# A change to a kernel

A Trainium2 kernel in Tile for eight cores. Each change is traced through the code before it is run; then its result is given, and at the end why.

## The inputs

From the reference program:

~~~python
kernel_name = 'mk_decoder_postln_d1_seqx_r4_6a3bc6'
~~~

The reference program's inputs, by name, type and shape, before any split over the cores:

~~~text
x: bfloat16 [64, 128, 256]
ctx_1024: bfloat16 [64, 128, 256]
L0_attn_Wq: bfloat16 [256, 256]
L0_attn_Wk: bfloat16 [256, 256]
L0_attn_Wv: bfloat16 [256, 256]
L0_attn_Wf: bfloat16 [256, 256]
L0_attn_bf: bfloat16 [256]
L0_attn_Wg: bfloat16 [256, 256]
L0_attn_Wout: bfloat16 [256, 256]
L0_attn_gamma: bfloat16 [256]
L0_attn_beta: bfloat16 [256]
L0_xattn_Wq: bfloat16 [256, 256]
L0_xattn_bq: bfloat16 [256]
L0_xattn_Wk: bfloat16 [256, 256]
L0_xattn_bk: bfloat16 [256]
L0_xattn_Wv: bfloat16 [256, 256]
L0_xattn_bv: bfloat16 [256]
L0_xattn_Wo: bfloat16 [256, 256]
L0_xattn_bo: bfloat16 [256]
L0_ffn_w_gate: bfloat16 [768, 256]
L0_ffn_w_up: bfloat16 [768, 256]
L0_ffn_w_down: bfloat16 [256, 768]
~~~

## The kernel

This version passes the check below. Parts that the changes do not touch are left out, as marked.

~~~python
from contextlib import ExitStack
import numpy as np
import ml_dtypes
import concourse.bass as bass
import concourse.tile as tile
from concourse import mybir
from concourse.replica_groups import CoreAddress, get_dma_mask_from_physical, logical_to_physical_core_id
BF = mybir.dt.bfloat16
F32 = mybir.dt.float32
I16 = mybir.dt.int16
U16 = mybir.dt.uint16
AF = mybir.ActivationFunctionType
ALU = mybir.AluOpType
AX = mybir.AxisListType
ALLC = [list(range(8))]
MAGIC = 12582912.0
STARTS = (0, 4, 8, 12)
CORES = ("core_a", "core_b", "hbm")
def input_shard_spec():
    return {
        "x": (CORES, None, None),
        "ctx_1024": (CORES, None, None),
        "L0_ffn_w_gate": (CORES, None),
        "L0_ffn_w_up": (CORES, None),
        "L0_ffn_w_down": (CORES, None),
    }
def _consts():
    r = np.arange(128)
    ident = np.eye(128, dtype=np.float32)
    chunk = r // 64
    ref = chunk * 64 + 31
    R, T = r[:, None], r[None, :]
    same = chunk[:, None] == chunk[None, :]
    mf = np.where(same & (R > ref[None, :]) & (R <= T), -1.0, 0.0) + np.where(
        same & (R > T) & (R <= ref[None, :]), 1.0, 0.0)
    s = np.arange(64)[None, :]
    ms = np.where((R > s) & (R <= 95), -1.0, 0.0)
    bd = (R // 16 == T // 16).astype(np.float32)
    caus = ((R % 64) <= np.arange(64)[None, :]).astype(np.float32)
    ones = np.ones((128, 256), np.float32)
    c = np.concatenate([ident, mf, ms, bd, caus, ones], axis=1)
    me = ((r // 16) % 2 == 0).astype(np.float32)
    f = np.stack([me, 1 - me, me * 0.25, (1 - me) * 0.25], axis=1).astype(np.float32)
    f = np.concatenate([f, ident], axis=1).astype(np.float32)
    return c.astype(ml_dtypes.bfloat16), f
def kernel(tc, ins, outs):
    nc = tc.nc
    V, S, G, PE, SY = nc.vector, nc.scalar, nc.gpsimd, nc.tensor, nc.sync
# ... lines 49 to 52 left out
    with (
        tc.tile_pool(name="const", bufs=1) as cp,
        tc.tile_pool(name="big", bufs=1) as bp,
        tc.tile_pool(name="st", bufs=4) as st,
        tc.tile_pool(name="mm", bufs=4, space=bass.MemoryType.PSUM) as pmm,
        tc.tile_pool(name="sc", bufs=2, space=bass.MemoryType.PSUM) as psc,
        ExitStack() as pa,
        ExitStack() as pf,
    ):
        ba = pa.enter_context(tc.tile_pool(name="ba", bufs=1))
        wk = pa.enter_context(tc.tile_pool(name="wk", bufs=4))
        CB = cp.tile([128, 768], BF, name="CB")
        SY.dma_start(out=CB[:], in_=cb_d[:, :])
        CF = cp.tile([128, 132], F32, name="CF")
        SY.dma_start(out=CF[:], in_=cf_d[:, :])
        ident = CB[:, 0:128]
        MF = CB[:, 128:256]
        MS = CB[:, 256:320]
        BD = CB[:, 320:448]
        CAUS = CB[:, 448:512]
        ones = CB[:, 512:768]
        identf = CF[:, 4:132]
        x_nat = ba.tile([128, 8, 256], BF, name="x_nat")
        c_nat = ba.tile([128, 8, 256], BF, name="c_nat")
        xr = ins["x"][:, :, :].rearrange("b s d -> s b d")
        cr = ins["ctx_1024"][:, :, :].rearrange("b s d -> s b d")
        def load_w(eng, key):
            t = cp.tile([128, 2, 256], BF, name=key)
            eng.dma_start(out=t[:], in_=ins[key][:, :].rearrange("(k p) o -> p k o", p=128))
            return t
        def load_row(key):
            t = cp.tile([1, 256], BF, name=key + "_r")
            SY.dma_start(out=t[:], in_=ins[key][:].rearrange("(o d) -> o d", o=1))
            return t
        def load_col(key):
            t = cp.tile([128, 2], BF, name=key + "_c")
            with nc.allow_non_contiguous_dma(reason="tiny"):
                SY.dma_start(out=t[:], in_=ins[key][:].rearrange("(k p) -> p k", p=128))
            return t
        SY.dma_start(out=x_nat[:, 0:4, :], in_=xr[:, 0:4, :])
        Wg = load_w(S, "L0_attn_Wg")
        Wvf = cp.tile([128, 2, 512], BF, name="Wvf")
        S.dma_start(out=Wvf[:, :, 256:512], in_=ins["L0_attn_Wf"][:, :].rearrange("(k p) o -> p k o", p=128))
        SY.dma_start(out=x_nat[:, 4:8, :], in_=xr[:, 4:8, :])
        bf_r = load_row("L0_attn_bf")
        S.dma_start(out=Wvf[:, :, 0:256], in_=ins["L0_attn_Wv"][:, :].rearrange("(k p) o -> p k o", p=128))
        Wk = load_w(S, "L0_attn_Wk")
        Wq = load_w(S, "L0_attn_Wq")
        SY.dma_start(out=c_nat[:, 0:4, :], in_=cr[:, 0:4, :])
        SY.dma_start(out=c_nat[:, 4:8, :], in_=cr[:, 4:8, :])
        wraw = {}
        for key in ("Wk", "Wv", "Wq", "Wo"):
            t = wk.tile([128, 2, 256], BF, name="wraw", bufs=4)
            SY.dma_start(out=t[:], in_=ins["L0_xattn_" + key][:, :].rearrange("(k p) o -> p k o", p=128))
            wraw[key] = t
        bk_b = load_col("L0_xattn_bk")
        gam_b = load_col("L0_attn_gamma")
        bet_b = load_col("L0_attn_beta")
        Wout = load_w(S, "L0_attn_Wout")
        wg_n = cp.tile([96, 256], BF, name="wg_n")
        wu_n = cp.tile([96, 256], BF, name="wu_n")
        wd_n = cp.tile([32, 768], BF, name="wd_n")
        SY.dma_start(out=wg_n[:], in_=ins["L0_ffn_w_gate"][:, :])
        SY.dma_start(out=wu_n[:], in_=ins["L0_ffn_w_up"][:, :])
        SY.dma_start(out=wd_n[:], in_=ins["L0_ffn_w_down"][:, :])
        bq_b = load_col("L0_xattn_bq")
        bo_r = load_row("L0_xattn_bo")
        bv_c = load_col("L0_xattn_bv")
        eps = cp.tile([128, 1], F32, name="eps")
        V.memset(eps[:], 1e-5)
        gam = cp.tile([128, 2], F32, name="gam")
        bet = cp.tile([128, 2], F32, name="bet")
        bq = cp.tile([128, 2], F32, name="bq")
        bk = cp.tile([128, 2], F32, name="bk")
        G.tensor_copy(bq[:], bq_b[:])
        G.tensor_copy(bk[:], bk_b[:])
        V.tensor_copy(gam[:], gam_b[:])
        V.tensor_copy(bet[:], bet_b[:])
        def transpose_pair(dst, src):
            ps = pmm.tile([128, 2, 2, 128], BF, name="mm")
            for b in range(2):
                for k in range(2):
                    PE.transpose(ps[:, k, b, :], src[:, b, k * 128:(k + 1) * 128], ident)
            V.tensor_copy(dst, ps[:].rearrange("p k b t -> p k (b t)"))
        lastexp = [None]
        def ln_stats(srcs):
            n = len(srcs)
            mv = st.tile([128, n, 2], F32, name="mv")
            for i, s_ in enumerate(srcs):
                b6 = st.tile([128, 6], F32, name="b6")
                V.bn_stats(b6[:], s_)
                V.bn_aggr(mv[:, i, :], b6[:])
            rs = st.tile([128, n], F32, name="rs")
            S.activation(rs[:], mv[:, :, 1], AF.Ln, bias=eps[:])
            lastexp[0] = S.activation(rs[:], rs[:], AF.Exp, scale=-0.5)
            return mv, rs
        def ln_apply(dst, src, mv, rs, i):
            V.tensor_scalar(out=dst, in0=src, scalar1=mv[:, i, 0:1], scalar2=rs[:, i:i + 1], op0=ALU.subtract, op1=ALU.mult)
        mywT = cp.tile([128, 576], BF, name="mywT")
        allw = bp.tile([128, 8, 576], BF, name="allw")
        wgu = bp.tile([128, 2, 2, 6, 8, 16], BF, name="wgu")
        def dequant(wn, P, nb, name):
            F = nb * 32
            am = st.tile([P, nb], F32, name="dq_am")
            w3 = wn[:].rearrange("p (n k) -> p n k", k=32)
            V.tensor_reduce(out=am[:], in_=w3, axis=AX.X, op=ALU.max, apply_absolute_value=True)
            sc = st.tile([P, nb], F32, name="dq_sc")
            V.tensor_scalar(out=sc[:], in0=am[:], scalar1=1.0 / 7.0, scalar2=1e-12, op0=ALU.mult, op1=ALU.max)
            rs = st.tile([P, nb], F32, name="dq_rs")
            V.reciprocal(rs[:], sc[:])
            t = wk.tile([P, nb, 32], F32, name="dq_t", bufs=1)
            G.tensor_tensor(out=t[:], in0=w3, in1=rs[:].unsqueeze(2).broadcast_to([P, nb, 32]), op=ALU.mult)
            q = wk.tile([P, nb, 32], I16, name="dq_q", bufs=1)
            V.tensor_scalar(out=q[:], in0=t[:], scalar1=7.0, scalar2=-8.0, op0=ALU.min, op1=ALU.max)
            o = wk.tile([P, nb, 32], BF, name="dq_" + name, bufs=1)
            G.tensor_tensor(out=o[:], in0=q[:], in1=sc[:].unsqueeze(2).broadcast_to([P, nb, 32]), op=ALU.mult)
            return o
        def ffn_weights():
            wgq = dequant(wg_n, 96, 8, "g")
# ... lines 172 to 175 left out
            for i, t in enumerate((wgq, wuq)):
                tf = t[:].rearrange("p n k -> p (n k)")
                for k in range(2):
                    ps = pmm.tile([128, 512], BF, name="mm")
                    PE.transpose(ps[:, 0:96], tf[:, k * 128:(k + 1) * 128], ident[0:96, 0:96])
                    V.tensor_copy(mywT[:, i * 192 + k * 96:i * 192 + (k + 1) * 96], ps[:, 0:96])
                yield
            wdp = wk.tile([32, 6, 8, 16], BF, name="wdp", bufs=1)
            G.tensor_copy(wdp[:], wdq[:].rearrange("p n k -> p (n k)").rearrange("p (r m j) -> p m r j", r=8, m=6, j=16))
            ps = pmm.tile([128, 512], BF, name="mm")
            for m in range(6):
                PE.transpose(ps[:, m * 32:(m + 1) * 32], wdp[:, m, :, :].rearrange("p r j -> p (r j)"), ident[0:32, 0:32])
            V.tensor_copy(mywT[:, 384:576], ps[:, 0:192])
            yield
            with tc.collective(replica_groups=ALLC, shared_outs=[allw[:]], sems=1) as cc:
                (recv,) = cc.sems
                inc = cc.remote_dma_broadcast_einops(allw[:], mywT[:], remote_sem=recv, repeat="R p f -> S p R f")
# ... lines 193 to 197 left out
        xT = ba.tile([128, 2, 1024], BF, name="xT")
        for p in range(4):
            transpose_pair(xT[:, :, p * 256:(p + 1) * 256], x_nat[:, 2 * p:2 * p + 2, :])
        sgT = ba.tile([128, 2, 1024], BF, name="sgT")
        for ot in range(2):
            for n in range(2):
                ps = pmm.tile([128, 512], F32, name="mm")
                for k in range(2):
                    PE.matmul(ps[:], Wg[:, k, ot * 128:(ot + 1) * 128], xT[:, k, n * 512:(n + 1) * 512], start=(k == 0), stop=(k == 1))
                silu = S.activation(sgT[:, ot, n * 512:(n + 1) * 512], ps[:], AF.Silu)
        with tc.issue_after(silu.ins):
            ld = S.preload_act_table_set("natural_log_exp_and_others")
        pa2 = ExitStack()
        pa2.enter_context(tc.issue_after(ld.ins))
        qT2 = ba.tile([128, 2, 2, 1024], BF, name="qT2")
        kT = ba.tile([128, 2, 1024], BF, name="kT")
        cT = ba.tile([128, 2, 1024], BF, name="cT")
        KT = ba.tile([128, 2, 1024], BF, name="KT")
        Vx = ba.tile([128, 8, 16, 17], BF, name="Vx")
        crow = cp.tile([1, 256], BF, name="crow")
        crow_b = cp.tile([128, 256], BF, name="crow_b")
        WT = {}
        G.memset(Vx[:, :, :, 16:17], 1.0)
        ebf = cp.tile([128, 256], F32, name="ebf")
        ps = pmm.tile([128, 512], F32, name="mm")
        PE.matmul(ps[:, 0:256], ones[0:1, 0:128], bf_r[:], start=True, stop=True)
        fu = cp.tile([128, 5], F32, name="fu")
        fe = cp.tile([128, 8], F32, name="fe")
        fv = cp.tile([128, 4, 2], F32, name="fv")
        rden = cp.tile([128, 8, 16], F32, name="rden")
        S.activation(ebf[:], ps[:, 0:256], AF.Exp, scale=-1.0, accum_out=fu[:, 4:5])
        def ctx_w():
            for key in ("Wk", "Wv", "Wq", "Wo"):
                WT[key] = cp.tile([128, 2, 256], BF, name=key + "T")
                transpose_pair(WT[key][:], wraw[key][:])
                yield
            ps = pmm.tile([128, 512], F32, name="mm")
            for k in range(2):
                PE.matmul(ps[0:1, 0:256], bv_c[:, k:k + 1], WT["Wo"][:, k, :], start=(k == 0), stop=False)
            PE.matmul(ps[0:1, 0:256], ones[0:1, 0:1], bo_r[:], start=False, stop=True)
            V.tensor_copy(crow[:], ps[0:1, 0:256])
            ps = pmm.tile([128, 512], F32, name="mm")
            PE.matmul(ps[:, 0:256], ones[0:1, 0:128], crow[:], start=True, stop=True)
            V.tensor_copy(crow_b[:], ps[:, 0:256])
        def ctx_kv(p):
            sl = slice(p * 256, (p + 1) * 256)
            transpose_pair(cT[:, :, sl], c_nat[:, 2 * p:2 * p + 2, :])
            yield
            ps = pmm.tile([128, 2, 256], F32, name="mm")
            for ot in range(2):
                for k in range(2):
                    PE.matmul(ps[:, ot, :], WT["Wk"][:, k, ot * 128:(ot + 1) * 128], cT[:, k, sl], start=(k == 0), stop=(k == 1))
# ... lines 250 to 252 left out
            ps = pmm.tile([128, 2, 256], F32, name="mm")
# ... lines 254 to 258 left out
        x1 = ba.tile([128, 8, 256], BF, name="x1")
        x2 = bp.tile([128, 8, 256], BF, name="x2")
        x2T = bp.tile([128, 2, 1024], BF, name="x2T")
        amx = bp.tile([128, 4], BF, name="amx")
        Wd2s = []
        for i in range(4):
            t = ba.tile([128, 2, 2, 256], BF, name=f"Wd2_{i}")
            G.memset(t[:], 0.0)
            Wd2s.append(t)
        def pair(p):
            tok = p * 256
            zps = pmm.tile([128, 2, 256], F32, name="mm")
# ... lines 271 to 274 left out
            u = wk.tile([128, 2, 256], F32, name="u", bufs=2)
            S.activation(u[:], zps[:], AF.Exp, scale=-1.0, accum_out=fu[:, p:p + 1])
            G.tensor_tensor(out=u[:], in0=u[:], in1=ebf[:].unsqueeze(1).broadcast_to([128, 2, 256]), op=ALU.mult)
            sp = wk.tile([128, 512], BF, name="sp")
            S.activation(sp[:], u[:].rearrange("p b c -> p (b c)"), AF.Ln, bias=1.0)
            yield
            vps = pmm.tile([128, 2, 256], F32, name="mm")
# ... lines 282 to 285 left out
            v = wk.tile([128, 2, 256], BF, name="v")
            S.copy(v[:], vps[:])
            yield
            kps = pmm.tile([128, 2, 256], F32, name="mm")
# ... lines 290 to 292 left out
            kn = wk.tile([64, 2, 256], BF, name="kn")
# ... lines 294 to 296 left out
            ps = pmm.tile([128, 2, 256], F32, name="mm")
# ... lines 298 to 300 left out
            qT = wk.tile([128, 2, 256], BF, name="qT", bufs=2)
# ... lines 302 to 305 left out
            ps = pmm.tile([128, 2, 256], F32, name="mm")
# ... lines 307 to 311 left out
            eps_ = pmm.tile([128, 512], F32, name="mm")
            PE.matmul(eps_[:], MF, sp[:], start=True, stop=True)
            Fd = wk.tile([128, 2, 256], BF, name="Fd")
            S.activation(Fd[:].rearrange("p b c -> p (b c)"), eps_[:], AF.Exp, accum_out=fe[:, 2 * p:2 * p + 1])
            Wd = wk.tile([128, 2, 256], BF, name="Wd")
            S.activation(Wd[:].rearrange("p b c -> p (b c)"), eps_[:], AF.Exp, scale=-1.0, accum_out=fe[:, 2 * p + 1:2 * p + 2])
            yield
            esp = pmm.tile([128, 512], F32, name="mm")
            PE.matmul(esp[0:64, :], MS, sp[:], start=True, stop=True)
            Ws = wk.tile([64, 2, 256], BF, name="Ws")
# ... lines 322 to 327 left out
            Sbd = wk.tile([128, 2, 2, 128], BF, name="Sbd")
            sps = pmm.tile([128, 2, 2, 128], F32, name="mm")
# ... lines 330 to 335 left out
            AT = wk.tile([128, 4, 2, 2, 2, 64], BF, name="AT", bufs=3)
            apt = [psc.tile([128, 2, 512], F32, name="sc") for _ in range(2)]
# ... lines 338 to 352 left out
            o = wk.tile([128, 2, 256], F32, name="o")
            for b in range(2):
                ops = pmm.tile([64, 2, 256], F32, name="mm")
# ... lines 356 to 372 left out
            n_ = wk.tile([128, 2, 256], BF, name="n_", bufs=3)
# ... lines 374 to 376 left out
            nT = pmm.tile([128, 2, 2, 128], BF, name="mm")
# ... lines 378 to 380 left out
            zT = wk.tile([128, 2, 256], BF, name="zT", bufs=3)
# ... lines 382 to 385 left out
            yps = pmm.tile([128, 2, 256], F32, name="mm")
# ... lines 387 to 393 left out
            x1c = wk.tile([128, 2, 256], BF, name="x1c")
# ... lines 395 to 397 left out
            x1T = wk.tile([128, 2, 256], BF, name="x1T", bufs=2)
            transpose_pair(x1T[:], x1[:, 2 * p:2 * p + 2, :])
            yield
            qps = pmm.tile([128, 2, 256], F32, name="mm")
# ... lines 402 to 404 left out
            Qs = wk.tile([128, 2, 256], BF, name="Qs", bufs=2)
            for ot in range(2):
                S.activation(Qs[:, ot, :], qps[:, ot, :], AF.Identity, bias=bq[:, ot:ot + 1])
            Q2 = wk.tile([128, 2, 2, 256], BF, name="Q2")
            for eo in range(2):
                V.tensor_scalar(out=Q2[:, eo], in0=Qs[:], scalar1=CF[:, 2 + eo:3 + eo], scalar2=None, op0=ALU.mult)
            at = wk.tile([128, 2, 256], BF, name="at")
            yield
            for b in range(2):
                bb = 2 * p + b
                PT = wk.tile([128, 4, 2, 2, 128], BF, name="PT", bufs=3)
                spt = [psc.tile([128, 2, 512], F32, name="sc") for _ in range(2)]
# ... lines 417 to 425 left out
                avp = pmm.tile([128, 16, 17], F32, name="mm")
# ... lines 427 to 436 left out
            aT = wk.tile([128, 2, 256], BF, name="aT", bufs=2)
            transpose_pair(aT[:], at[:])
            yield
            y2 = pmm.tile([128, 2, 256], F32, name="mm")
# ... lines 441 to 466 left out
        def ex_start(m, k):
            dg = st.tile([128, 2, 128], BF, name="ex_dg")
            for j in range(k):
                V.tensor_scalar(out=dg[:, j, :], in0=ident, scalar1=m[:, j:j + 1], scalar2=None, op0=ALU.mult)
            pt = pmm.tile([128, 2, 128], F32, name="mm")
            PE.matmul(pt[:, 0:k, :], ones[:, 0:128], dg[:, 0:k, :], start=True, stop=True)
            return pt
        def ex_send(pt, k):
            m1 = st.tile([128, k], F32, name=f"ex_m1{k}")
            V.tensor_reduce(out=m1[:, 0:k], in_=pt[:, 0:k, :], axis=AX.X, op=ALU.max)
            ev = st.tile([128, 8, k], F32, name=f"ex_ev{k}")
            with tc.collective(replica_groups=ALLC, shared_outs=[ev[:]], sems=1) as cc:
                (recv,) = cc.sems
                inc = cc.remote_dma_broadcast_einops(ev[:], m1[:], remote_sem=recv, repeat="R p f -> S p R f")
                cc.wait_inc(recv, inc, acquire=[ev[:]])
            return ev
        def ex_end(ev, k):
            m2 = st.tile([128, k], F32, name=f"ex_m2{k}")
            V.tensor_reduce(out=m2[:, 0:k], in_=ev[:, :, 0:k].rearrange("p r f -> p f r"), axis=AX.X, op=ALU.max)
            return m2
        def exchange(m, k):
            return ex_end(ex_send(ex_start(m, k), k), k)
        def ts(out, in0, s1, s2=None, op0=ALU.mult, op1=ALU.bypass):
            V.tensor_scalar(out=out, in0=in0, scalar1=s1, scalar2=s2, op0=op0, op1=op1)
        Q1 = 1.0 / 32767.0
        sc = cp.tile([128, 24], F32, name="scal")
        s_x, r_x, s_g, r_g, s_u, r_u, sg16, s_t, c_t, s_tu, s_o, c_o, s_tuq, flag_a, trl, thr, flag = (sc[:, i:i + 1] for i in range(17))
        pa.close()
        bp = pf.enter_context(tc.tile_pool(name="bf", bufs=1, reuse_waits="tile"))
        wk = pf.enter_context(tc.tile_pool(name="wkf", bufs=2, reuse_waits="tile"))
        fl = st.tile([128, 8], F32, name="fl")
        fm = st.tile([128, 8], F32, name="fm")
        V.tensor_reduce(out=fm[:, 0:1], in_=fu[:], axis=AX.X, op=ALU.max)
        V.tensor_reduce(out=fm[:, 1:2], in_=fe[:], axis=AX.X, op=ALU.max)
        V.tensor_reduce(out=fm[:, 2:3], in_=fv[:], axis=AX.XY, op=ALU.max)
        V.tensor_reduce(out=fm[:, 3:4], in_=rden[:], axis=AX.XY, op=ALU.max)
        V.tensor_reduce(out=fm[:, 4:5], in_=rden[:], axis=AX.XY, op=ALU.min)
        for j, (lim, op) in enumerate(((3e9, ALU.is_lt), (5e34, ALU.is_lt), (1e30, ALU.is_lt), (1e25, ALU.is_lt), (1e-30, ALU.is_gt))):
            ts(fl[:, j:j + 1], fm[:, j:j + 1], lim, op0=op)
        def warm(n, rhs):
            ps = pmm.tile([128, 512], F32, name="mm")
            for _ in range(n):
                PE.matmul(ps[:], ident, rhs, start=True, stop=True, skip_group_check=True)
        am = st.tile([128, 2], BF, name="am")
        V.tensor_reduce(out=fl[:, 5:6], in_=fl[:, 0:5], axis=AX.X, op=ALU.min)
        ts(am[:, 1:2], fl[:, 5:6], -1.0, 1.0, ALU.mult, ALU.add)
        V.tensor_reduce(out=am[:, 0:1], in_=amx[:], axis=AX.X, op=ALU.max)
        m2 = exchange(am, 2)
        xi = wk.tile([128, 2, 1024], I16, name="xi", bufs=1)
        xq = bp.tile([128, 2, 1024], BF, name="xq")
        gu = bp.tile([128, 2, 6, 1024], BF, name="gu")
        gq = bp.tile([128, 6, 1024], I16, name="gq")
        uq = bp.tile([128, 6, 1024], I16, name="uq")
        t0 = bp.tile([128, 6, 1024], BF, name="t0")
        def quant_x(m2):
            ts(s_x, m2[:, 0:1], Q1, 1e-12, ALU.mult, ALU.max)
            V.reciprocal(r_x, s_x)
            for n in range(2):
                sl = slice(n * 512, (n + 1) * 512)
                ts(xi[:, :, sl], x2T[:, :, sl], r_x)
                V.tensor_copy(xq[:, :, sl], xi[:, :, sl])
        def ffn_mm(j, m):
            ps = psc.tile([128, 2, 512], F32, name="sc")
            for k in range(2):
                for n in range(2):
                    PE.matmul(ps[:, n, :], wgu[:, j, k, m].rearrange("p r i -> p (r i)"), xq[:, k, n * 512:(n + 1) * 512], start=(k == 0), stop=(k == 1))
            S.activation(gu[:, j, m], ps[:].rearrange("p n t -> p (n t)"), AF.Copy, scale=s_x)
        def scales_g(m2):
            ts(trl, m2[:, 0:1], m2[:, 1:2], Q1, ALU.max, ALU.mult)
            ts(s_g, trl, 1e-12, op0=ALU.max)
            V.reciprocal(r_g, s_g)
            ts(sg16, s_g, 1.0 / 65536.0)
        warm(10, x2T[:, 1, 512:1024])
        quant_x(m2)
        V.tensor_copy(flag_a, m2[:, 1:2])
        ms = tc.manual_schedule(engines={mybir.EngineType.PE, mybir.EngineType.Activation, mybir.EngineType.DVE, mybir.EngineType.Pool})
        ms.__enter__()
        acc = bp.tile([128, 2, 1024], BF, name="acc")
        parts_u = st.tile([128, 6], BF, name="parts")
        parts_o = st.tile([128, 6], BF, name="parts")
        def red(parts, t, m):
            V.tensor_reduce(out=parts[:, m:m + 1], in_=t[:, m], axis=AX.X, op=ALU.max, apply_absolute_value=True)
        for m in range(6):
            ffn_mm(0, m)
            for i, op in enumerate((ALU.max, ALU.min)):
                if m == 1:
                    V.tensor_tensor(out=acc[:, i], in0=gu[:, 0, 0], in1=gu[:, 0, 1], op=op)
                elif m > 1:
                    V.tensor_tensor(out=acc[:, i], in0=acc[:, i], in1=gu[:, 0, m], op=op)
        for w in (512, 256):
            for i, op in enumerate((ALU.max, ALU.min)):
                V.tensor_tensor(out=acc[:, i, 0:w], in0=acc[:, i, 0:w], in1=acc[:, i, w:2 * w], op=op)
        ffn_mm(1, 0)
        am = st.tile([128, 2], BF, name="am")
        mn = st.tile([128, 1], BF, name="mn")
        V.tensor_reduce(out=mn[:], in_=acc[:, 1, 0:256], axis=AX.X, op=ALU.min)
        V.tensor_reduce(out=am[:, 0:1], in_=acc[:, 0, 0:256], axis=AX.X, op=ALU.max)
        ts(am[:, 1:2], mn[:], -1.0)
        ffn_mm(1, 1)
        ffn_mm(1, 2)
        pt = ex_start(am, 2)
        red(parts_u, gu[:, 1], 0)
        evg = ex_send(pt, 2)
        red(parts_u, gu[:, 1], 1)
        ffn_mm(1, 3)
        m2g = ex_end(evg, 2)
        scales_g(m2g)
        for m in range(2):
            ts(gq[:, m], gu[:, 0, m], r_g)
        gm = st.tile([128, 1], I16, name="gm")
        ts(gm[:], m2g[:, 0:1], r_g)
        sm = st.tile([128, 1], F32, name="sm")
        S.activation(sm[:], gm[:], AF.Sigmoid, scale=s_g)
        su = st.tile([128, 1], U16, name="su")
        tm = st.tile([128, 1], BF, name="tm")
        ffn_mm(1, 4)
        ffn_mm(1, 5)
        red(parts_u, gu[:, 1], 2)
        ts(su[:], sm[:], 65536.0, 65535.0, ALU.mult, ALU.min)
        ts(thr, s_g, 32767.0 * 7.7e-6, 0.29, ALU.mult, ALU.add)
        ts(gq[:, 2], gu[:, 0, 2], r_g)
        V.tensor_tensor(out=tm[:], in0=gm[:], in1=su[:], op=ALU.mult)
        def scales_t(tmax):
            V.tensor_tensor(out=trl, in0=tmax, in1=sg16, op=ALU.mult)
            ts(s_t, trl, Q1, 1e-12, ALU.mult, ALU.max)
            V.reciprocal(c_t, s_t)
            V.tensor_tensor(out=c_t, in0=c_t, in1=sg16, op=ALU.mult)
        red(parts_u, gu[:, 1], 3)
        scales_t(tm[:])
        V.tensor_tensor(out=flag, in0=trl, in1=thr, op=ALU.is_le)
        V.tensor_tensor(out=flag, in0=flag, in1=flag_a, op=ALU.add)
        ts(gq[:, 3], gu[:, 0, 3], r_g)
        red(parts_u, gu[:, 1], 4)
        ts(gq[:, 4], gu[:, 0, 4], r_g)
        red(parts_u, gu[:, 1], 5)
        am = st.tile([128, 2], BF, name="am")
        V.tensor_reduce(out=am[:, 0:1], in_=parts_u[:], axis=AX.X, op=ALU.max)
        pt = ex_start(am, 1)
        ts(gq[:, 5], gu[:, 0, 5], r_g)
        evu = ex_send(pt, 1)
        def scales_u(m2):
            ts(s_u, m2, Q1, 1e-12, ALU.mult, ALU.max)
            V.reciprocal(r_u, s_u)
        o0t = gu[:, 0]
        sqs, tqs = [None] * 6, [None] * 6
        def sig(m):
            sg = wk.tile([128, 1024], F32, name="sg", bufs=3)
            r = S.activation(sg[:], gq[:, m], AF.Sigmoid, scale=s_g)
            sqs[m] = wk.tile([128, 1024], U16, name="sq", bufs=5)
            S.activation(sqs[m][:], sg[:], AF.Copy, scale=65536.0)
            return r
        def tt0(m):
            V.tensor_tensor(out=t0[:, m], in0=gq[:, m], in1=sqs[m][:], op=ALU.mult)
        def ttq(m):
            tqs[m] = wk.tile([128, 1024], I16, name="tq", bufs=4)
            ts(tqs[m][:], t0[:, m], c_t)
        def uqa(m):
            S.activation(uq[:, m], gu[:, 1, m], AF.Copy, scale=r_u)
        def oo(m):
            V.tensor_tensor(out=o0t[:, m], in0=tqs[m][:], in1=uq[:, m], op=ALU.mult)
        sig(0)
        sig(1)
        tt0(0)
        m2u = ex_end(evu, 1)
        ttq(0)
        scales_u(m2u[:])
        tt0(1)
        ts(uq[:, 0], gu[:, 1, 0], r_u)
        ttq(1)
        oo(0)
        ts(uq[:, 1], gu[:, 1, 1], r_u)
        red(parts_o, o0t, 0)
        oo(1)
        V.tensor_tensor(out=s_tu, in0=s_t, in1=s_u, op=ALU.mult)
        sig(2)
        uqa(2)
        sig(3)
        uqa(3)
        sig(4)
        lsig = sig(5)
        uqa(4)
        uqa(5)
        ld_ln = S.preload_act_table_set("natural_log_exp_and_others")
        red(parts_o, o0t, 1)
        tt0(2)
        ts(s_tuq, s_tu, Q1)
        tt0(3)
        ttq(2)
        ttq(3)
        oo(2)
        oo(3)
        red(parts_o, o0t, 2)
        tt0(4)
        red(parts_o, o0t, 3)
        ttq(4)
        tt0(5)
        oo(4)
        ttq(5)
        red(parts_o, o0t, 4)
        oo(5)
        red(parts_o, o0t, 5)
        warm(8, o0t[:, 4, 0:512])
        am = st.tile([128, 2], BF, name="am")
        V.tensor_reduce(out=am[:, 0:1], in_=parts_o[:], axis=AX.X, op=ALU.max)
        pt = ex_start(am, 1)
        warm(10, o0t[:, 5, 0:512])
        m2 = ex_end(ex_send(pt, 1), 1)
        ts(s_o, m2[:, 0:1], s_tuq, 1e-12, ALU.mult, ALU.max)
        V.reciprocal(c_o, s_o)
        V.tensor_tensor(out=c_o, in0=c_o, in1=s_tu, op=ALU.mult)
        oq = gu[:, 1]
        pieces = ((0, 1), (1, 1), (2, 2), (4, 2), (6, 2))
        y3s, yfs, mvs, rss = {}, {}, {}, {}
        def oint(i, cast):
            f, n = pieces[i]
            sl = slice(f * 128, (f + n) * 128)
            oi = wk.tile([128, 6, 256], I16, name="oi", bufs=4)
            ts(oi[:, :, 0:n * 128], o0t[:, :, sl], c_o)
            if cast is V:
                V.tensor_copy(oq[:, :, sl], oi[:, :, 0:n * 128])
            else:
                S.copy(oq[:, :, sl], oi[:, :, 0:n * 128])
        def down(i):
            f, n = pieces[i]
            y3s[i] = pmm.tile([128, 2, 256], F32, name="mm")
            for b in range(n):
                for m in range(6):
                    PE.matmul(y3s[i][:, b, :], oq[:, m, (f + b) * 128:(f + b + 1) * 128], allw[:, :, 384 + m * 32:384 + (m + 1) * 32], start=(m == 0), stop=(m == 5))
        def resid(i):
            f, n = pieces[i]
            yf = wk.tile([128, 2, 256], F32, name="yf", bufs=4)
            V.scalar_tensor_tensor(out=yf[:, 0:n], in0=y3s[i][:, 0:n], scalar=s_o, in1=x2[:, f:f + n, :], op0=ALU.mult, op1=ALU.add)
            yfs[i] = yf
            mvs[i], rss[i] = ln_stats([yf[:, b, :] for b in range(n)])
        def fin(i):
            f, n = pieces[i]
            yf, mv, rs = yfs[i], mvs[i], rss[i]
            if n == 2:
                nm = st.tile([128, 1], F32, name="nm")
                V.tensor_scalar(out=nm[:], in0=mv[:, 1, 0:1], scalar1=rs[:, 1:2], scalar2=-1.0, op0=ALU.mult, op1=ALU.mult)
                S.activation(res[:, f + 1, :], yf[:, 1, :], AF.Identity, scale=rs[:, 1:2], bias=nm[:])
            ln_apply(res[:, f, :], yf[:, 0, :], mv, rs, 0)
        res = bp.tile([128, 8, 256], BF, name="res")
        allr = bp.tile([128, 8, 8, 256], BF, name="allr")
        oint(0, V)
        oint(1, S)
        down(0)
        down(1)
        resid(0)
        oint(2, S)
        down(2)
        fin(0)
        resid(1)
        oint(3, S)
        down(3)
        fin(1)
        resid(2)
        oint(4, S)
        down(4)
        fin(2)
        resid(3)
        fin(3)
        resid(4)
        fin(4)
        ms.__exit__(None, None, None)
        ov = out[:, :, :].rearrange("(r b) s d -> s r b d", r=8)
        with tc.collective(replica_groups=ALLC, shared_outs=[allr[:]], sems=len(pieces)) as cc:
            for arm in tc.SwitchCoreId([mybir.EngineType.Pool, mybir.EngineType.SP], n=128):
                rank = arm.logical % 8
                src = logical_to_physical_core_id(arm.logical, 0)
                dst = logical_to_physical_core_id(arm.logical - rank, 0)
                to = CoreAddress.from_physical(dst)
                mask = get_dma_mask_from_physical(src, dst)
                if rank:
                    for i, (f, n) in enumerate(pieces):
                        cc.remote_dma(allr[:, rank, f:f + n, :], res[:, f:f + n, :], remote_sem=cc.sems[i],
                                      pid=to.pnc, routing_id=to.rid, dma_engine_mask=mask)
                else:
                    cc.wait_entry_barrier(synchronizes=[allr[:]])
                    for i, (f, n) in enumerate(pieces):
                        bs = slice(f, f + n)
                        inc = sum(bin(get_dma_mask_from_physical(logical_to_physical_core_id(arm.logical + r, 0), dst)).count("1") for r in range(1, 8))
                        SY.dma_start(out=ov[:, 0, bs, :], in_=res[:, bs, :])
                        cc.wait_inc(cc.sems[i], inc, acquire=[allr[:, 1:8, bs, :]])
                        for b in range(f, f + n):
                            SY.dma_start(out=ov[:, 1:8, b, :], in_=allr[:, 1:8, b, :])
~~~

## The check

Each version is built for the chip and then run in the instruction-level simulator with its race detector on. The run must end, and the outputs must be finite and agree with the reference within bounds. A version can fail by a data race, a semaphore race, a deadlock, NaN or inf, wrong values, a read of memory that it has not written, or a refusal by the build. The simulator fills memory that was never written with NaN and refuses most reads of bytes that still belong to an earlier tile. Tile gives a tile its slot at its first write; tiles of one tag take their slots in the order in which the code first writes them, while other ready work may be reordered; a deadlock over slots is found when the kernel is built.

## Change 1, to the kernel above

~~~diff
--- before.py
+++ after.py
@@ -116,6 +116,7 @@
         SY.dma_start(out=wu_n[:], in_=ins["L0_ffn_w_up"][:, :])
         SY.dma_start(out=wd_n[:], in_=ins["L0_ffn_w_down"][:, :])
         bq_b = load_col("L0_xattn_bq")
+        bf_c = load_col("L0_attn_bf")
         bo_r = load_row("L0_xattn_bo")
         bv_c = load_col("L0_xattn_bv")
         eps = cp.tile([128, 1], F32, name="eps")
@@ -595,6 +596,8 @@
         scales_t(tm[:])
         V.tensor_tensor(out=flag, in0=trl, in1=thr, op=ALU.is_le)
         V.tensor_tensor(out=flag, in0=flag, in1=flag_a, op=ALU.add)
+        flag_i = st.tile([128, 1], mybir.dt.int32, name="flag_i")
+        ts(flag_i[:], flag, 0.0, 1.0, ALU.mult, ALU.add)
         ts(gq[:, 3], gu[:, 0, 3], r_g)
         red(parts_u, gu[:, 1], 4)
         ts(gq[:, 4], gu[:, 0, 4], r_g)
@@ -662,6 +665,7 @@
         tt0(5)
         oo(4)
         ttq(5)
+        slow = nc.values_load(flag_i[0:1, 0:1], min_val=0, max_val=2, skip_runtime_bounds_check_because="only compared with 0")
         red(parts_o, o0t, 4)
         oo(5)
         red(parts_o, o0t, 5)
@@ -670,7 +674,172 @@
         V.tensor_reduce(out=am[:, 0:1], in_=parts_o[:], axis=AX.X, op=ALU.max)
         pt = ex_start(am, 1)
         warm(10, o0t[:, 5, 0:512])
-        m2 = ex_end(ex_send(pt, 1), 1)
+        evd = ex_send(pt, 1)
+        ms.__exit__(None, None, None)
+        with tc.If(slow > 0), tc.tile_pool(name="fb", bufs=1) as fb:
+            zx = gu[:, 1, 0:2].rearrange("p m t -> p (m t)").rearrange("p (b d) -> p b d", d=256)
+            zc = gu[:, 1, 2:4].rearrange("p m t -> p (m t)").rearrange("p (b d) -> p b d", d=256)
+            zxT, zcT = gu[:, 1, 4:6], gu[:, 0, 0:2]
+            SY.dma_start(out=zx, in_=xr[:, :, :])
+            SY.dma_start(out=zc, in_=cr[:, :, :])
+            for p in range(4):
+                transpose_pair(zxT[:, :, p * 256:(p + 1) * 256], zx[:, 2 * p:2 * p + 2, :])
+                transpose_pair(zcT[:, :, p * 256:(p + 1) * 256], zc[:, 2 * p:2 * p + 2, :])
+            bf_f = fb.tile([128, 2], F32, name="bf_f")
+            V.tensor_copy(bf_f[:], bf_c[:])
+            oT = fb.tile([128, 2, 1024], F32, name="oT")
+            def proj(w, n):
+                ps = pmm.tile([128, 512], F32, name="mm")
+                for k in range(2):
+                    PE.matmul(ps[:], w(k), zxT[:, k, n * 512:(n + 1) * 512], start=(k == 0), stop=(k == 1))
+                return ps
+            for ct in range(2):
+                for n in range(2):
+                    cs = slice(ct * 128, ct * 128 + 128)
+                    gT = fb.tile([128, 512], F32, name="gT")
+                    S.activation(gT[:], proj(lambda k: Wvf[:, k, 256 + ct * 128:384 + ct * 128], n)[:], AF.Sigmoid, bias=bf_f[:, ct:ct + 1])
+                    V.memset(gT[:].rearrange("p (b t) -> p b t", t=128)[:, :, 0:1], 0.0)
+                    vT = fb.tile([128, 512], F32, name="vT")
+                    V.tensor_copy(vT[:], proj(lambda k: Wvf[:, k, cs], n)[:])
+                    oc = oT[:, ct, n * 512:(n + 1) * 512]
+                    for j in range(16):
+                        wr = fb.tile([128, 2, 2, 8, 16], BF, name="wr")
+                        for i, w in enumerate((Wk, Wq)):
+                            for k in range(2):
+                                V.tensor_copy(wr[:, i, k], w[:, k, cs].rearrange("p (h j) -> p h j", j=16)[:, :, j:j + 1].broadcast_to([128, 8, 16]))
+                        kv = fb.tile([128, 512], F32, name="kv")
+                        V.tensor_tensor(out=kv[:], in0=vT[:], in1=proj(lambda k: wr[:, 0, k].rearrange("p h j -> p (h j)"), n)[:], op=ALU.mult)
+                        sj = fb.tile([128, 512], F32, name="sj")
+                        V.tensor_tensor_scan(out=sj[:], data0=gT[:], data1=kv[:], initial=0.0, op0=ALU.mult, op1=ALU.add)
+                        qj = proj(lambda k: wr[:, 1, k].rearrange("p h j -> p (h j)"), n)
+                        if j == 0:
+                            V.tensor_tensor(out=oc, in0=sj[:], in1=qj[:], op=ALU.mult)
+                        else:
+                            V.tensor_tensor(out=sj[:], in0=sj[:], in1=qj[:], op=ALU.mult)
+                            V.tensor_tensor(out=oc, in0=oc, in1=sj[:], op=ALU.add)
+            for b in range(8):
+                tk = slice(b * 128, (b + 1) * 128)
+                ops = pmm.tile([128, 512], F32, name="mm")
+                for ct in range(2):
+                    PE.transpose(ops[:, ct * 128:(ct + 1) * 128], oT[:, ct, tk], identf)
+                mv, rs = ln_stats([ops[:, 0:256]])
+                zn = fb.tile([128, 256], BF, name="zn")
+                ln_apply(zn[:], ops[:, 0:256], mv, rs, 0)
+                zT = fb.tile([128, 2, 128], BF, name="zT")
+                for k in range(2):
+                    nT = pmm.tile([128, 128], BF, name="mm")
+                    PE.transpose(nT[:], zn[:, k * 128:(k + 1) * 128], ident)
+                    ts(zT[:, k], nT[:], gam[:, k:k + 1], bet[:, k:k + 1], ALU.mult, ALU.add)
+                    gp = pmm.tile([128, 128], F32, name="mm")
+                    for i in range(2):
+                        PE.matmul(gp[:], Wg[:, i, k * 128:(k + 1) * 128], zxT[:, i, tk], start=(i == 0), stop=(i == 1))
+                    sl = fb.tile([128, 128], BF, name="sl")
+                    S.activation(sl[:], gp[:], AF.Silu)
+                    V.tensor_tensor(out=zT[:, k], in0=zT[:, k], in1=sl[:], op=ALU.mult)
+                yps = pmm.tile([128, 256], F32, name="mm")
+                PE.matmul(yps[:], ident, zx[:, b, :], start=True, stop=False)
+                for k in range(2):
+                    PE.matmul(yps[:], zT[:, k, :], Wout[:, k, :], start=False, stop=(k == 1))
+                mv, rs = ln_stats([yps[:]])
+                x1b = fb.tile([128, 256], BF, name="x1b")
+                ln_apply(x1b[:], yps[:], mv, rs, 0)
+                x1cb = fb.tile([128, 256], BF, name="x1cb")
+                V.tensor_tensor(out=x1cb[:], in0=x1b[:], in1=crow_b[:], op=ALU.add)
+                x1Tb = fb.tile([128, 2, 128], BF, name="x1Tb")
+                Kb = fb.tile([128, 2, 128], BF, name="Kb")
+                Qb = fb.tile([128, 2, 2, 128], BF, name="Qb")
+                for k in range(2):
+                    nT = pmm.tile([128, 128], BF, name="mm")
+                    PE.transpose(nT[:], x1b[:, k * 128:(k + 1) * 128], ident)
+                    V.tensor_copy(x1Tb[:, k], nT[:])
+                for ot in range(2):
+                    kp = pmm.tile([128, 2, 128], F32, name="mm")
+                    for i, (key, src) in enumerate((("Wk", zcT[:, :, tk]), ("Wq", x1Tb[:]))):
+                        for k in range(2):
+                            PE.matmul(kp[:, i], WT[key][:, k, ot * 128:(ot + 1) * 128], src[:, k], start=(k == 0), stop=(k == 1))
+                    S.activation(Kb[:, ot], kp[:, 0], AF.Identity, bias=bk[:, ot:ot + 1])
+                    qf = fb.tile([128, 128], F32, name="qf")
+                    S.activation(qf[:], kp[:, 1], AF.Identity, bias=bq[:, ot:ot + 1])
+                    for eo in range(2):
+                        ts(Qb[:, ot, eo], qf[:], CF[:, 2 + eo:3 + eo])
+                vp = pmm.tile([128, 256], F32, name="mm")
+                for k in range(2):
+                    PE.matmul(vp[:], zcT[:, k, tk], WT["Wv"][:, k, :], start=(k == 0), stop=(k == 1))
+                Vb = fb.tile([128, 256], BF, name="Vb")
+                V.tensor_copy(Vb[:], vp[:])
+                ab = fb.tile([128, 256], BF, name="ab")
+                for ct in range(2):
+                    sps = psc.tile([128, 8, 128], F32, name="sc")
+                    for h in range(8):
+                        rows = slice(32 * (h // 2), 32 * (h // 2) + 32)
+                        PE.matmul(sps[:, h], Qb[rows, ct, h % 2], Kb[rows, ct], start=True, stop=True, skip_group_check=True)
+                    mx = fb.tile([128, 8], F32, name="mx")
+                    V.tensor_reduce(out=mx[:], in_=sps[:], axis=AX.X, op=ALU.max)
+                    sf = fb.tile([128, 8, 128], F32, name="sf")
+                    V.tensor_tensor(out=sf[:], in0=sps[:], in1=mx[:].unsqueeze(2).broadcast_to([128, 8, 128]), op=ALU.subtract)
+                    S.activation(sf[:], sf[:], AF.Exp)
+                    dn = fb.tile([128, 8], F32, name="dn")
+                    V.tensor_reduce(out=dn[:], in_=sf[:], axis=AX.X, op=ALU.add)
+                    V.reciprocal(dn[:], dn[:])
+                    pb = fb.tile([128, 8, 128], BF, name="pb")
+                    V.tensor_tensor(out=pb[:], in0=sf[:], in1=dn[:].unsqueeze(2).broadcast_to([128, 8, 128]), op=ALU.mult)
+                    tp = pmm.tile([128, 8, 128], BF, name="mm")
+                    for h in range(8):
+                        PE.transpose(tp[:, h], pb[:, h], ident)
+                    pt = fb.tile([128, 8, 128], BF, name="pt")
+                    V.tensor_copy(pt[:], tp[:])
+                    av = pmm.tile([128, 128], F32, name="mm")
+                    for h in range(8):
+                        PE.matmul(av[:, h * 16:(h + 1) * 16], pt[:, h], Vb[:, ct * 128 + h * 16:ct * 128 + (h + 1) * 16], start=(h == 0), stop=(h == 7), skip_group_check=True)
+                    V.tensor_copy(ab[:, ct * 128:(ct + 1) * 128], av[:])
+                aTb = fb.tile([128, 2, 128], BF, name="aTb")
+                for k in range(2):
+                    nT = pmm.tile([128, 128], BF, name="mm")
+                    PE.transpose(nT[:], ab[:, k * 128:(k + 1) * 128], ident)
+                    V.tensor_copy(aTb[:, k], nT[:])
+                y2 = pmm.tile([128, 256], F32, name="mm")
+                PE.matmul(y2[:], ident, x1cb[:], start=True, stop=False)
+                for k in range(2):
+                    PE.matmul(y2[:], aTb[:, k], WT["Wo"][:, k, :], start=False, stop=(k == 1))
+                mv, rs = ln_stats([y2[:]])
+                ln_apply(x2[:, b, :], y2[:], mv, rs, 0)
+            for p in range(4):
+                transpose_pair(x2T[:, :, p * 256:(p + 1) * 256], x2[:, 2 * p:2 * p + 2, :])
+                V.tensor_reduce(out=amx[:, p:p + 1], in_=x2[:, 2 * p:2 * p + 2, :], axis=AX.XY, op=ALU.max, apply_absolute_value=True)
+            def exmax(*parts):
+                am = st.tile([128, 2], BF, name="am")
+                for i, a in enumerate(parts):
+                    V.tensor_reduce(out=am[:, i:i + 1], in_=a, axis=AX.X, op=ALU.max)
+                return exchange(am, len(parts))
+            quant_x(exmax(amx[:]))
+            parts_g = st.tile([128, 6], BF, name="parts_g")
+            for m in range(6):
+                for j, pr in enumerate((parts_g, parts_u)):
+                    ffn_mm(j, m)
+                    red(pr, gu[:, j], m)
+            mgu = exmax(parts_g[:], parts_u[:])
+            ts(s_g, mgu[:, 0:1], Q1, 1e-12, ALU.mult, ALU.max)
+            V.reciprocal(r_g, s_g)
+            ts(sg16, s_g, 1.0 / 65536.0)
+            scales_u(mgu[:, 1:2])
+            for m in range(6):
+                ts(gq[:, m], gu[:, 0, m], r_g)
+                sig(m)
+                tt0(m)
+                red(parts_g, t0, m)
+            scales_t(exmax(parts_g[:])[:, 0:1])
+            for m in range(6):
+                ttq(m)
+                uqa(m)
+                oo(m)
+                red(parts_o, o0t, m)
+            V.tensor_tensor(out=s_tu, in0=s_t, in1=s_u, op=ALU.mult)
+            ts(s_tuq, s_tu, Q1)
+            V.tensor_copy(evd[:, :, 0], exmax(parts_o[:])[:, 0:1].broadcast_to([128, 8]))
+        pl = pf.enter_context(tc.tile_pool(name="late", bufs=1, reuse_waits="tile"))
+        ms = tc.manual_schedule(engines={mybir.EngineType.PE, mybir.EngineType.Activation, mybir.EngineType.DVE, mybir.EngineType.Pool})
+        ms.__enter__()
+        m2 = ex_end(evd, 1)
         ts(s_o, m2[:, 0:1], s_tuq, 1e-12, ALU.mult, ALU.max)
         V.reciprocal(c_o, s_o)
         V.tensor_tensor(out=c_o, in0=c_o, in1=s_tu, op=ALU.mult)
@@ -680,7 +849,7 @@
         def oint(i, cast):
             f, n = pieces[i]
             sl = slice(f * 128, (f + n) * 128)
-            oi = wk.tile([128, 6, 256], I16, name="oi", bufs=4)
+            oi = pl.tile([128, 6, 256], I16, name="oi", bufs=4)
             ts(oi[:, :, 0:n * 128], o0t[:, :, sl], c_o)
             if cast is V:
                 V.tensor_copy(oq[:, :, sl], oi[:, :, 0:n * 128])
@@ -694,7 +863,7 @@
                     PE.matmul(y3s[i][:, b, :], oq[:, m, (f + b) * 128:(f + b + 1) * 128], allw[:, :, 384 + m * 32:384 + (m + 1) * 32], start=(m == 0), stop=(m == 5))
         def resid(i):
             f, n = pieces[i]
-            yf = wk.tile([128, 2, 256], F32, name="yf", bufs=4)
+            yf = pl.tile([128, 2, 256], F32, name="yf", bufs=4)
             V.scalar_tensor_tensor(out=yf[:, 0:n], in0=y3s[i][:, 0:n], scalar=s_o, in1=x2[:, f:f + n, :], op0=ALU.mult, op1=ALU.add)
             yfs[i] = yf
             mvs[i], rss[i] = ln_stats([yf[:, b, :] for b in range(n)])
@@ -706,8 +875,8 @@
                 V.tensor_scalar(out=nm[:], in0=mv[:, 1, 0:1], scalar1=rs[:, 1:2], scalar2=-1.0, op0=ALU.mult, op1=ALU.mult)
                 S.activation(res[:, f + 1, :], yf[:, 1, :], AF.Identity, scale=rs[:, 1:2], bias=nm[:])
             ln_apply(res[:, f, :], yf[:, 0, :], mv, rs, 0)
-        res = bp.tile([128, 8, 256], BF, name="res")
-        allr = bp.tile([128, 8, 8, 256], BF, name="allr")
+        res = pl.tile([128, 8, 256], BF, name="res")
+        allr = pl.tile([128, 8, 8, 256], BF, name="allr")
         oint(0, V)
         oint(1, S)
         down(0)
~~~

### Trace

1. The hunks in order.
- `bf_c = load_col("L0_attn_bf")`: a new [128,2] BF tile in `cp`, filled by an SP DMA.
- `flag_i`: a new [128,1] int32 tile in `st`, written by VectorE through `ts(flag_i[:], flag, 0.0, 1.0, ALU.mult, ALU.add)`.
- `slow = nc.values_load(flag_i[0:1, 0:1], ...)`: a register load placed between `ttq(5)` and `red(parts_o, o0t, 4)`.
- The last exchange is split into `evd = ex_send(pt, 1)` and a later `ex_end(evd, 1)`. Between them the manual schedule closes, a `tc.If(slow > 0)` body with pool `fb` follows, and the schedule reopens.
- The body touches `gu`, `x2`, `x2T`, `amx`, `gq`, `uq`, `t0`, the scalars in `sc`, PSUM tags "mm" and "sc", and runs four exchanges.
- `oi`, `yf`, `res` and `allr` move from `wk`/`bp` to a new pool `pl`, opened after `fb` closes.

2. Is the body executed? `flag_i` gets flag * 0.0 + 1.0. `flag` is a sum of a comparison and the exchanged `flag_a`, so it is finite and the result is 1 for either outcome. `slow > 0` therefore holds on every core. The body runs always, its exchanges are entered by all eight cores alike, and 1 lies inside `min_val=0, max_val=2`. `flag_i` is written before the load. Everything in the body must be legal and right.

3. Who owns the bytes of the first loads? `zx` is `gu[:, 1, 0:2]`, 2*1024 elements viewed as 8*256; `zc` is planes 2:4, `zxT` planes 4:6, and `zcT` is `gu[:, 0, 0:2]`. The old readers of `gu[:, 1]` are `red`, `uqa` and the `ts` into `uq`; the old readers of `o0t` are `red` and `warm`. Tile records accesses on `gu`, so the overwrites wait. After the b loop `ffn_mm` rewrites all 12 planes, and no later line reads `zx`, `zc`, `zxT` or `zcT`. Closed.

4. Names moved from the released pools: `ba` and the old `wk` are closed by `pa.close()`. The body uses `Wvf`, `Wk`, `Wq`, `Wg`, `Wout`, `WT`, `crow_b`, `bk`, `bq`, `gam`, `bet` and `CF`, all from `cp`. `xr` and `cr` are DRAM views. `x2`, `x2T` and `amx` came from the first `bp`, pool "big", which stays open. No read goes to a released tile.

5. Recurrence, ct=0, n=0. `gT` covers 512 columns, four batches of 128 tokens; the memset of column 0 of each batch makes the scan drop the previous batch's state. For j=0 `wr` picks column j of each head and repeats it 16 times, so `kv` is v[c]*k[head(c),j]; the scan runs over `gT`, then is multiplied by `qj`; j=0 writes `oc`, j=1 to 15 add to it. At ct=1, n=1 the slice is `oT[:, 1, 512:1024]`. Each VectorE op has at most one PSUM operand: `vT`, `sj` and `oc` are in SBUF. Whether the main path's scaling agrees cannot be seen in full, since its attention lines are left out; the gate `Sigmoid(z + bf)` agrees with the printed `exp(-z)*ebf` followed by `Ln(1+u)`.

6. Slots. `fb` has bufs=1; each of `gT`, `vT`, `wr`, `kv`, `sj` is consumed before its next first write. `proj` keeps one bank at a time, two at most around `kv` and `qj`, against four for "mm". For `ex_ev1` the order is `evu`, `evd`, then three from one-column `exmax` calls: the fifth takes `evu`'s slot, whose last read was `ex_end(evu, 1)`. `evd` keeps its slot until the read after the If. `parts_u` and `parts_o` are two tiles of a four-slot tag. For "sq", five slots, `tt0(m)` follows `sig(m)` at once; "tq" is likewise consumed by `oo(m)`. No cycle appears.

7. Space. `oi` 12288, `yf` 8192, `res` 4096 and `allr` 32768 bytes moved without growth. `fb` is dominated by `oT` 8192 and `sf` 4096 and sums to roughly 30 KiB, less than the 56 KiB of `pl`, which opens after it closes. The peak is thus not raised beyond the tiny `bf_c` and `parts_g` tiles and the few bytes of `flag_i`.

8. Accumulation bits. `av`: h=0 carries `start=True`, h=1..7 write other columns whose bits that start cleared, so they overwrite. `kp`: the group i=0 ends before i=1 starts in the same bank, so a clear does no harm. The `yps` and `y2` groups are sequential. These close on the zero-region rule of the Trainium skill, "PSUM — Partial Sum Buffer".

9. Cross-attention scores. `sps = psc.tile([128, 8, 128], F32, name="sc")` is 4096 bytes per partition, two banks: h=0..3 fill bank 0 of the tile, h=4..7 fill bank 1. The matmul takes `Qb[rows, ct, h % 2]` and `Kb[rows, ct]` with `rows = slice(32 * (h // 2), ...+32)`.
- h=0, 1: rows 0-31, row tile 0, bank 0, columns 0-255.
- h=2, 3: rows 32-63, row tile 1, bank 0, columns 256-511.
- h=4, 5: row tile 2, bank 1. h=6, 7: row tile 3, bank 1.
The output spans all 128 partitions, so every quadrant is shared.

10. Does anything order h=1 before h=2? Both are on TensorE, with no read or wait between them; queue order is all there is. The Trainium skill, "PSUM — Partial Sum Buffer", says that different row tiles cannot access one PSUM bank at the same time and that software must synchronise them; it measured the collision error at four or more fp32 columns, and here there are 128. The Trainium skill, "TensorE: Matmul & The Clock Gate", has matmuls of different row groups running concurrently, about 4 ns apart, although they start and finish in order. Tile leaves this pair to queue order only. So h=1 with h=2, and h=5 with h=6, are unordered writers of one bank, for every ct and b. `skip_group_check=True` concerns groups, not this.

11. Would the numbers show it otherwise? Columns are disjoint and each matmul is a complete group, so an in-order model without a bank check would give right scores: K=32 with the `CF` mask leaving one 16-wide head times 0.25. The softmax subtracts the maximum, so it stays finite.

12. Remaining places. `evd[:, :, 0]` gets the new maximum broadcast to 8, and `ex_end` reduces it to the same value. `s_tu` and `s_tuq` are recomputed before use. `resid` reads the rewritten `x2`. `res` and `allr` are written after the body; `fb`'s bytes pass to `pl` through Tile's releases. Activation tables after the branch: the skill places loads per block, so Ln after Sigmoid is covered there.

13. Weighing. The forced branch makes the score matmuls certain to execute, and their bank sharing between row tiles holds on every schedule. The rest of the body traces consistently, with the hidden main-path scaling as a smaller doubt for values. The forecast is a PSUM bank conflict between `sps[:, 1]` and `sps[:, 2]`; the remaining chance is that the check lets PE queue order stand.

Verdict before the run: it fails with a data race (chance of passing: 35 in 100).

### Result

The version failed with a data race.

~~~text
concourse.bass_interp.WorkerRaceCondition: Worker process crashed during simulation: 1 (exit code 1), 2 (exit code 1), 3 (exit code 1), 4 (exit code 1), 5 (exit code 1), 6 (exit code 1), 7 (exit code 1), 8 (exit code 1)
Worker 1 raised bass_rust.PsumBankConflict: PSUM bank conflict (core 0): PE WRITE(sc_3243) and the earlier PE WRITE(sc_3243) both use PSUM bank 4, partitions 0-31, and nothing orders them: the earlier instruction is PE instruction #2446 and engine PE is only synchronized with PE instructions through #2442. PSUM collision: two Tensor Engine matmuls from different row tiles (stationary operands at SBUF partitions 0 and 32, tiling mode 32x128) write the same PSUM bank quadrant (partitions 0-127 and 0-127) without ordering. The PE array runs different row tiles of one tiling mode concurrently; on  [cut]
Prior Instruction I-3245 :  PE Matmult out=[dt.float32@sc_3243_set+128:[[1024, 128], [1, 128]]] in=[dt.bfloat16@Kb_3209_set:[[256, 32], [1, 128]], dt.bfloat16@Qb_3210_set+128:[[512, 32], [1, 128]]] start_tensor_calc=True stop_tensor_calc=True tile_size=(32, 128) tile_position=(0, 0) ldweights=False  layer=timed_kernel
Current Instruction I-3246 :  PE Matmult out=[dt.float32@sc_3243_set+256:[[1024, 128], [1, 128]]] in=[dt.bfloat16@Kb_3209_set+8192:[[256, 32], [1, 128]], dt.bfloat16@Qb_3210_set+16384:[[512, 32], [1, 128]]] start_tensor_calc=True stop_tensor_calc=True tile_size=(32, 128) tile_position=(32, 0) ldweights=False  layer=timed_kernel
Prior Instruction Traceback:
File "kernel.py", line 775, in kernel
PE.matmul(sps[:, h], Qb[rows, ct, h % 2], Kb[rows, ct], start=True, stop=True, skip_group_check=True)
~~~

## Trying a fix

Steps 9 and 10 already found this: I-3245 is h=1 (row tile 0, `sc_3243_set+128`), I-3246 is h=2 (row tile 32, +256), both in PSUM bank 4 without order. The message's explanation is cut. Each of the four row tiles can get a bank of its own.

~~~diff
--- before.py
+++ after.py
@@ -770,12 +770,15 @@
                 ab = fb.tile([128, 256], BF, name="ab")
                 for ct in range(2):
-                    sps = psc.tile([128, 8, 128], F32, name="sc")
+                    spt = [psc.tile([128, 2, 4, 128], F32, name="sc") for _ in range(2)]
                     for h in range(8):
                         rows = slice(32 * (h // 2), 32 * (h // 2) + 32)
-                        PE.matmul(sps[:, h], Qb[rows, ct, h % 2], Kb[rows, ct], start=True, stop=True, skip_group_check=True)
+                        PE.matmul(spt[h // 4][:, (h // 2) % 2, h % 2], Qb[rows, ct, h % 2], Kb[rows, ct], start=True, stop=True, skip_group_check=True)
                     mx = fb.tile([128, 8], F32, name="mx")
-                    V.tensor_reduce(out=mx[:], in_=sps[:], axis=AX.X, op=ALU.max)
                     sf = fb.tile([128, 8, 128], F32, name="sf")
-                    V.tensor_tensor(out=sf[:], in0=sps[:], in1=mx[:].unsqueeze(2).broadcast_to([128, 8, 128]), op=ALU.subtract)
+                    for i in range(4):
+                        hs = slice(2 * i, 2 * i + 2)
+                        sp_i = spt[i // 2][:, i % 2, 0:2]
+                        V.tensor_reduce(out=mx[:, hs], in_=sp_i, axis=AX.X, op=ALU.max)
+                        V.tensor_tensor(out=sf[:, hs], in0=sp_i, in1=mx[:, hs].unsqueeze(2).broadcast_to([128, 2, 128]), op=ALU.subtract)
                     S.activation(sf[:], sf[:], AF.Exp)
                     dn = fb.tile([128, 8], F32, name="dn")
~~~

Heads 2i and 2i+1 share row tile i and now a bank that no other row tile writes. The pair of "sc" tiles fills the pool's two slots, four banks, and each is read out before the next `ct` rewrites it, so no slot cycle arises. Only written columns are read, and head order in `sf` is kept. What remains is a fault hidden behind the first: the later exchanges, or values that rest on left-out main-path lines. Chance of passing: 74 in 100.

The patched version was refused by the build.

~~~text
(TensorTensor: I-518)Source Kernel "test_kernel:timed_kernel"File "kernel.py",line 169 [INTERNAL_ERROR] [NCC_IBIR766] Instruction I-518 (TensorTensor) cannot run on engine Pool: the Pool engine does not support a mixed int/float TensorTensor (in0=int16, in1=float32). This is an instruction-specific engine requirement. Please check if the opcode is allowed to run on this engine with this exact instruction configuration. - Please open a support ticket at https:/issues/new. You may also be able to obtain more information using the 'XLA_IR_DEBUG' and 'XLA_HLO_DEBUG' environment variables.
~~~

### A second try, on top of the first

The bank conflict no longer shows, and a different refusal does. I-518 is a TensorTensor on Pool with in0=int16 and in1=float32. Among the printed lines only `G.tensor_tensor(out=o[:], in0=q[:], in1=sc[:]...)` in `dequant` fits: `q` is I16 and `sc` F32. The two other products on `G` take only BF or F32. Neither change 1 nor the first patch wrote this line, and the message does not show why the earlier version was accepted. A repair can give Pool two float inputs of the same values. `q` holds rounded integers from -8 to 7, exact in F32. `t` has the shape of `q` and is dead once `q` is written, so VectorE can copy `q` back into it. No new tile or slot is needed.

~~~diff
--- before.py
+++ after.py
@@ -167,5 +167,6 @@
             V.tensor_scalar(out=q[:], in0=t[:], scalar1=7.0, scalar2=-8.0, op0=ALU.min, op1=ALU.max)
             o = wk.tile([P, nb, 32], BF, name="dq_" + name, bufs=1)
-            G.tensor_tensor(out=o[:], in0=q[:], in1=sc[:].unsqueeze(2).broadcast_to([P, nb, 32]), op=ALU.mult)
+            V.tensor_copy(t[:], q[:])
+            G.tensor_tensor(out=o[:], in0=t[:], in1=sc[:].unsqueeze(2).broadcast_to([P, nb, 32]), op=ALU.mult)
             return o
         def ffn_weights():
~~~

Pool now multiplies F32 by F32, as it already does for `u` and `ebf`. The copy into `t` waits for the read that made `q`, and the next `dequant` takes the single `dq_t` slot after the product, so no cycle or larger space total follows. The integers pass unchanged, so the weights keep their values. The risk is a further refusal at a left-out line or in the branch, since only one instruction was named. Chance of passing: 70 in 100.

The patched version passed the check.

The last run passes with both patches in place. As `flag_i` is 1, it ran the branch, its later exchanges and the new score loop; it was not run on a chip. Both faults are cured with nothing switched off. Given up: one `ct`'s scores now take both "sc" slots, so the next `ct`'s wait for their readout. The refusal alone had not shown the conflict gone. A separate bank for each row tile is one cure and not the only one: writes of different row tiles that are ordered by a wait could share a bank. Whether a left-out line mixes types on Pool was not visible.

## Why change 1 failed

The rule stands in the Trainium skill's page "PSUM — Partial Sum Buffer": different row tiles may not write one bank at the same time, and software has to keep them apart. Within one tile, with no read or wait between them, Tile adds only queue order between TensorE accesses. Before the change, no printed matmul or transpose started its contraction rows at a partition other than 0; for the left-out score loops, the printed pairs of `[128, 2, 512]` tiles make one bank per row tile likely.

The second rule comes from the build's message: as it puts it, Pool does not support this TensorTensor, which mixes an integer and a float input (in0=int16, in1=float32). The product of `q` and `sc` in `dequant` did so before the change too, and the messages do not show why it was accepted then. Copying `q` into the F32 tile `t` gives Pool two float inputs with the same values.

A run of the failing version on a chip would be at fault too: the skill measured error 1004 at four or more fp32 columns, and 128 are written here.

The trace in hindsight. Steps 9 and 10 decided it: the heads' row tiles were set against the banks, and the pair in the message was named. Step 10's pairs are a subset; heads 0 and 1 share that bank with both heads 2 and 3. Step 5 left the main path's scaling open because those lines are left out. The passing run of the patched version took the forced branch, so its values agree within the check's bounds, and the later exchanges and the reuse of `evd` in steps 6 and 12 held. The trace did not look at the Pool product in `dequant`, a line that the change left alone.

To carry over. When a change slices a matmul's contraction rows into groups that start at different partitions, list for each matmul its row tile, its PSUM bank and the 32-partition quadrants that it writes. Two different row tiles of one tiling mode writing one quadrant of one bank with only TensorE queue order between them are a conflict, even at disjoint columns. For each `tensor_tensor` on Pool, also compare the inputs' types: the build can refuse an integer with a float, as it refused int16 with float32 here.
